# A change to a kernel

A Trainium2 kernel in Tile. Each change is traced through the code before it is run; then its result is given, and at the end why.

## The inputs

From the reference program:

~~~python
kernel_name = 'mk_seq_preln_d1_jaxref_r8_9670b2'
~~~

The reference program's inputs, by name, type and shape:

~~~text
L0_attn_x: float32 [16, 256, 128]
L0_attn_Wq: float32 [128, 128]
L0_attn_Wk: float32 [128, 128]
L0_attn_Wv: float32 [128, 128]
L0_attn_Wo: float32 [128, 128]
L0_ffn_Wqkv: float32 [6, 128, 3072]
L0_ffn_q_scale: float32 [6, 64]
L0_ffn_k_scale: float32 [6, 64]
L0_ffn_Wo: float32 [6, 1024, 128]
L0_ffn_ln_g: float32 [6, 128]
L0_ffn_ln_b: float32 [6, 128]
L0_ffn_W1: float32 [6, 128, 682]
L0_ffn_b1: float32 [6, 682]
L0_ffn_W2: float32 [6, 341, 128]
L0_ffn_b2: float32 [6, 128]
~~~

## The kernel

This version passes the check below.

~~~python
from contextlib import ExitStack
import concourse.bass as bass
import concourse.tile as tile
from concourse import mybir
from concourse._compat import with_exitstack
F32 = mybir.dt.float32
BF16 = mybir.dt.bfloat16
I32 = mybir.dt.int32
AF = mybir.ActivationFunctionType
ALU = mybir.AluOpType
AX = mybir.AxisListType
PSUM = bass.MemoryType.PSUM
NSEQ, S, E = 16, 256, 128
DEPTH = 6
HEADS = 16
DH = 64
INNER = HEADS * DH
NCH = INNER // 128
NG = HEADS // 4
WIN = 32
DI = 341
DI_PARTS = [(0, 128), (128, 128), (256, 85)]
NEG = -1.0e30
NEG2 = -(2.0**80)
C_ID, C_CEN, C_BLK, C_MEAN, C_POW = 0, 128, 256, 320, 321
C_CAUS, C_ONE, C_MASK = 325, 1349, 1350
C_ALL = 2374
V_G, V_B, V_B2, V_B1, V_QK = 0, 1, 2, 3, 9
V_ALL = 13
@with_exitstack
def tile_transformer(
    ctx: ExitStack,
    tc: tile.TileContext,
    x: bass.AP,
    wq: bass.AP,
    wk: bass.AP,
    wv: bass.AP,
    wo: bass.AP,
    f_wqkv: bass.AP,
    f_wo: bass.AP,
    f_w1: bass.AP,
    f_w2: bass.AP,
    f_vecs: bass.AP,
    consts: bass.AP,
    tables: bass.AP,
    out: bass.AP,
):
    nc = tc.nc
    P = 128
    const = ctx.enter_context(tc.tile_pool(name="const", bufs=1))
    cst = const.tile([P, C_CAUS], F32, name="cst")
    nc.sync.dma_start(cst, consts[:, 0:C_CAUS])
    ident = cst[:, C_ID : C_ID + 128]
    center = cst[:, C_CEN : C_CEN + 128]
    blk = [cst[:, C_BLK + 32 * k : C_BLK + 32 * k + 32] for k in range(2)]
    mean1 = cst[:, C_MEAN : C_MEAN + 1]
    mhalf = cst[:, C_POW : C_POW + 4]
    vecs = const.tile([P, DEPTH, V_ALL], F32, name="vecs")
    ident_b = const.tile([P, P], BF16, name="ident_b")
    nc.vector.tensor_copy(ident_b, ident)
    mask_b = const.tile([P, 2, 512], BF16, name="mask_b")
    qks = const.tile([P, DEPTH, 2, 2], F32, name="qks")
    yT = [const.tile([P, 2 * S], F32, name=f"yT_{b}") for b in range(NSEQ // 2)]
    def rsqrt(dst, src):
        n = dst.shape[-1]
        nc.gpsimd.tensor_tensor(dst, src, mhalf[:, :n], ALU.pow)
    last = {}
    engines = {e.engine for e in (nc.tensor, nc.vector, nc.scalar, nc.gpsimd)}
    def in_order(traced, pinned):
        for i in nc.cur_bb.bb.instructions[traced:]:
            if i.engine not in engines:
                continue
            if pinned and i.engine in last:
                tc.add_manual_dep(
                    i,
                    last[i.engine],
                    mybir.DependencyInfo(mybir.DependencyClass.NoSync, mybir.DependencyReason.DATA),
                    reason="in_order",
                )
            last[i.engine] = i.name
    with ExitStack() as st:
        wpool = st.enter_context(tc.tile_pool(name="w1", bufs=1))
        p4 = st.enter_context(tc.tile_pool(name="s1p4", bufs=4))
        p2 = st.enter_context(tc.tile_pool(name="s1p2", bufs=2))
        epool = st.enter_context(tc.tile_pool(name="w1e", bufs=1))
        e2 = st.enter_context(tc.tile_pool(name="s1e2", bufs=2))
        e3 = st.enter_context(tc.tile_pool(name="s1e3", bufs=3))
        ps_a = st.enter_context(tc.tile_pool(name="ps_a", bufs=6, space=PSUM))
        ps_b = st.enter_context(tc.tile_pool(name="ps_b", bufs=2, space=PSUM))
        def psum_b(name):
            return ps_b.tile([P, 512], F32, tag="b", name=name)
        x1 = [wpool.tile([P, 2, E], F32, name=f"x1_{s}") for s in range(NSEQ)]
        nc.sync.dma_start(x1[0], x[0].rearrange("(t p) e -> p t e", p=P))
        cst1 = epool.tile([P, C_ALL - C_CAUS], F32, name="cst1")
        nc.sync.dma_start(cst1, consts[:, C_CAUS:])
        one8 = cst1[:, C_ONE - C_CAUS : C_ONE - C_CAUS + 1]
        causal_b = epool.tile([P, 2, 4, P], BF16, name="causal_b")
        nc.vector.tensor_copy(causal_b, cst1[:, 0:1024].rearrange("p (a r n) -> p a r n", a=2, r=4))
        wq_sb = epool.tile([P, 512], F32, name="wq_sb")
        wk_sb = epool.tile([P, 512], F32, name="wk_sb")
        wv_sb = wpool.tile([P, E], F32, name="wv_sb")
        wo_sb = wpool.tile([P, E], F32, name="wo_sb")
        nc.scalar.dma_start(wq_sb, wq)
        nc.scalar.dma_start(wk_sb, wk)
        nc.scalar.dma_start(wv_sb, wv)
        nc.scalar.dma_start(wo_sb, wo)
        for s in range(1, NSEQ):
            nc.sync.dma_start(x1[s], x[s].rearrange("(t p) e -> p t e", p=P))
        nc.scalar.dma_start(vecs, f_vecs)
        for k in range(2):
            for half in range(2):
                for quarter in range(4):
                    r = 32 * quarter
                    col = V_QK + 2 * k + (half + quarter) % 2
                    nc.gpsimd.tensor_copy(qks[r : r + 32, :, k, half], vecs[r : r + 32, :, col])
        nc.gpsimd.tensor_copy(
            mask_b.rearrange("p a n -> p (a n)"), cst1[:, C_MASK - C_CAUS : C_MASK - C_CAUS + 1024]
        )
        vaug = [wpool.tile([P, 2, 16, 32], F32, name=f"vaug_{i}") for i in range(3)]
        for va in vaug:
            nc.gpsimd.memset(va, 0.0)
            nc.gpsimd.memset(va[:, :, :, 8:9], 1.0)
        tops = [epool.tile([P, 2, 4, 4, 32], F32, name=f"tops_{i}") for i in range(2)]
        for m in tops:
            nc.gpsimd.memset(m, 0.0)
        xns1, xnT1, q4s, k4s, q5s, exs1, o1s, ons, oTs, part = ({} for _ in range(10))
        def normed(s, tag):
            src = x1[s]
            stats = p4.tile([P, 2, 6], F32, tag="stats", name=f"st_{tag}{s}")
            mv = p4.tile([P, 2, 2], F32, tag="mv", name=f"mv_{tag}{s}")
            for t in range(2):
                nc.vector.bn_stats(stats[:, t, :], src[:, t, :])
                nc.vector.bn_aggr(mv[:, t, :], stats[:, t, :])
            var = p4.tile([P, 2], F32, tag="var", name=f"var_{tag}{s}")
            nc.vector.tensor_scalar(var, mv[:, :, 1], 1e-5, None, ALU.add)
            rstd = p4.tile([P, 2], F32, tag="rstd", name=f"rstd_{tag}{s}")
            rsqrt(rstd, var)
            xn = p2.tile([P, 2, E], F32, tag=f"xn{tag}", name=f"xn_{tag}{s}")
            for t in range(2):
                nc.gpsimd.tensor_scalar(
                    xn[:, t, :], src[:, t, :], mv[:, t, 0:1], rstd[:, t : t + 1], ALU.subtract, ALU.mult
                )
            xns1[s, tag] = xn
        def turned(s, tag):
            xn = xns1.pop((s, tag))
            if tag == "a":
                dst = xnT1[s] = p2.tile([P, S], F32, tag="xnT", name=f"xnT_{s}")
            else:
                dst = yT[s // 2][:, (s % 2) * S : (s % 2 + 1) * S]
            ps = psum_b(f"lnT_{tag}{s}")
            for t in range(2):
                nc.tensor.transpose(ps[:, t * P : (t + 1) * P], xn[:, t, :], ident)
            if tag == "a":
                nc.vector.tensor_copy(dst, ps[:, :S])
            else:
                nc.scalar.copy(dst, ps[:, :S])
        def project_qk(s, of_q):
            if of_q:
                dst = q4s[s] = e2.tile([P, 4, S], F32, tag="q4", name=f"q4_{s}")
            else:
                dst = k4s[s] = e3.tile([P, 4, S], F32, tag="k4", name=f"k4_{s}")
            w = wq_sb if of_q else wk_sb
            for gg in range(2):
                ps = psum_b(f"qk1_{s}").rearrange("p (g n) -> p g n", g=2)
                for g in range(2):
                    c = (2 * gg + g) * P
                    nc.tensor.matmul(ps[:, g, :], w[:, c : c + P], xnT1[s], start=True, stop=True)
                d = dst[:, 2 * gg : 2 * gg + 2]
                if of_q:
                    nc.scalar.copy(d, ps)
                else:
                    nc.vector.tensor_scalar(d, ps, one8, None, ALU.add)
        def project_v1(s):
            xnT = xnT1.pop(s)
            ps = psum_b(f"v1_{s}")
            for t in range(2):
                nc.tensor.matmul(ps[:, t * P : (t + 1) * P], xnT[:, t * P : (t + 1) * P], wv_sb, start=True, stop=True)
            nc.scalar.copy(
                vaug[s % 3][:, :, :, 0:8], ps[:, :S].rearrange("p (t h d) -> p t h d", t=2, d=8)
            )
        BLOCKS = ((0, 0), (1, 0), (1, 1))
        def round_of(name, down, across, a, b, masked):
            ps = [ps_a.tile([P, 512], F32, tag="a", name=f"{name}_{i}") for i in range(4)]
            if masked is not None:
                for r in range(4):
                    for i in range(4):
                        row = slice(32 * i, 32 * i + 32)
                        nc.tensor.matmul(
                            ps[i][32 * r : 32 * r + 32, :],
                            ident_b[row, row],
                            causal_b[row, masked, r].unsqueeze(1).to_broadcast([32, 4, P]),
                            start=True, stop=False, skip_group_check=True,
                        )
            for g in range(4):
                for i in range(4):
                    r = slice(32 * i, 32 * i + 32)
                    nc.tensor.matmul(
                        ps[i][:, g * P : (g + 1) * P],
                        a[r, g, down * P : (down + 1) * P],
                        b[r, g, across * P : (across + 1) * P],
                        start=masked is None,
                        stop=True,
                        skip_group_check=True,
                    )
            return ps
        def largest(s, rd):
            top = tops[s % 2]
            bq, bk = BLOCKS[rd]
            ps = round_of(f"sc1_{s}_{rd}", bq, bk, q4s[s], k4s[s], 0 if bq == bk else None)
            if rd:
                part[rd] = p2.tile([P, 4, 4], F32, tag=f"part{rd}", name=f"part_{s}_{rd}")
            for i in range(4):
                dst = part[rd][:, i, :] if rd else top[:, 0, :, i, 8]
                nc.vector.tensor_reduce(dst, ps[i].rearrange("p (g n) -> p g n", g=4), AX.X, ALU.max)
            if rd == 2:
                nc.vector.tensor_tensor(
                    top[:, 1, :, :, 8].rearrange("p g i -> p i g"), part[1], part[2], ALU.max
                )
        def lower(s):
            q4 = q4s.pop(s)
            q5 = q5s[s] = e2.tile([P, 4, S], F32, tag="q5", name=f"q5_{s}")
            for gg in range(2):
                ps = psum_b(f"mT_{s}_{gg}").rearrange("p (g n) -> p g n", g=2)
                for g in range(2):
                    for t in range(2):
                        nc.tensor.transpose(
                            ps[:, g, t * P : (t + 1) * P],
                            tops[s % 2][:, t, 2 * gg + g].rearrange("p i d -> p (i d)"),
                            ident,
                        )
                h = slice(2 * gg, 2 * gg + 2)
                nc.vector.tensor_tensor(q5[:, h], q4[:, h], ps, ALU.subtract)
        def weights(s, rd):
            bq, bk = BLOCKS[rd]
            ps = round_of(f"st1_{s}_{rd}", bk, bq, k4s[s], q5s[s], 1 if bq == bk else None)
            ex = exs1[s, rd] = p2.tile([P, 4, 4, P], F32, tag=f"ex1{rd}", name=f"ex1_{s}_{rd}")
            for i in range(4):
                nc.scalar.activation(
                    ex[:, i].rearrange("p g n -> p (g n)"), ps[i], AF.Exp, scale=float(8.0**-0.5)
                )
        def values(s, gg):
            va = vaug[s % 3]
            if gg == 0:
                o1s[s] = p2.tile([P, 4, S], F32, tag="o1", name=f"o1_{s}")
            ps = psum_b(f"po1_{s}_{gg}").rearrange("p (g n) -> p g n", g=2)
            for g in range(2):
                for rd, (bq, bk) in enumerate(BLOCKS):
                    for i in range(4):
                        nc.tensor.matmul(
                            ps[32 * i : 32 * i + 32, g, bq * P : (bq + 1) * P],
                            va[:, bk, 8 * gg + 4 * g + i, :],
                            exs1[s, rd][:, i, 2 * gg + g, :],
                            start=(bk == 0),
                            stop=(bk == bq),
                            skip_group_check=True,
                        )
            nc.scalar.copy(o1s[s][:, 2 * gg : 2 * gg + 2, :], ps)
        def divide(s):
            o_ = o1s.pop(s)
            on_ = ons[s] = p2.tile([P, 2, 16, 8], F32, tag="on", name=f"on_{s}")
            for t in range(2):
                ps = psum_b(f"ot1_{s}_{t}")
                for g in range(4):
                    nc.tensor.transpose(ps[:, g * P : (g + 1) * P], o_[:, g, t * P : (t + 1) * P], ident)
                ps = ps.rearrange("p (h d) -> p h d", d=32)
                rec = p4.tile([P, 16], F32, tag="rec1", name=f"rec1_{s}_{t}")
                nc.vector.reciprocal(rec, ps[:, :, 8])
                nc.vector.tensor_tensor(
                    on_[:, t], ps[:, :, 0:8], rec.unsqueeze(2).to_broadcast([P, 16, 8]), ALU.mult
                )
        def join(s):
            on_ = ons.pop(s)
            oT = oTs[s] = p2.tile([P, S], F32, tag="oT1", name=f"oT1_{s}")
            ps = psum_b(f"oT1_{s}")
            for t in range(2):
                nc.tensor.transpose(
                    ps[:, t * P : (t + 1) * P], on_[:, t].rearrange("p h d -> p (h d)"), ident
                )
            nc.scalar.copy(oT, ps[:, :S])
        def finish(s):
            oT = oTs.pop(s)
            ps = psum_b(f"pr1_{s}")
            for t in range(2):
                c = slice(t * P, (t + 1) * P)
                nc.tensor.matmul(ps[:, c], oT[:, c], wo_sb, start=True, stop=True)
            nc.vector.tensor_tensor(
                x1[s], ps[:, :S].rearrange("p (t e) -> p t e", t=2), x1[s], ALU.add
            )
            nc.sync.dma_start(out[s].rearrange("(t p) e -> p t e", p=P), x1[s])
        def on(s, f, *a):
            if 0 <= s < NSEQ:
                f(s, *a)
        for s in range(-3, NSEQ + 3):
            traced = len(nc.cur_bb.bb.instructions)
            on(s, largest, 0)
            on(s - 2, values, 0)
            on(s - 2, values, 1)
            on(s - 1, weights, 0)
            on(s - 2, divide)
            on(s + 2, turned, "a")
            on(s - 3, normed, "b")
            on(s, largest, 1)
            on(s + 1, project_qk, True)
            on(s - 1, weights, 1)
            on(s + 1, project_qk, False)
            on(s + 3, normed, "a")
            on(s, largest, 2)
            on(s + 1, project_v1)
            on(s - 2, join)
            on(s - 3, turned, "b")
            on(s - 1, weights, 2)
            on(s, lower)
            on(s - 2, finish)
            in_order(traced, True)
    with ExitStack() as st:
        p4 = st.enter_context(tc.tile_pool(name="p4", bufs=4))
        wpool = st.enter_context(tc.tile_pool(name="w2", bufs=1))
        p1 = st.enter_context(tc.tile_pool(name="p1", bufs=1))
        p2 = st.enter_context(tc.tile_pool(name="p2", bufs=2))
        p3 = st.enter_context(tc.tile_pool(name="p3", bufs=3))
        e2 = st.enter_context(tc.tile_pool(name="e2", bufs=2))
        e6 = st.enter_context(tc.tile_pool(name="e6", bufs=6))
        f5 = st.enter_context(tc.tile_pool(name="f5", bufs=5))
        f4 = st.enter_context(tc.tile_pool(name="f4", bufs=4))
        f2 = st.enter_context(tc.tile_pool(name="f2", bufs=2))
        fpool = st.enter_context(tc.tile_pool(name="f1", bufs=1))
        ps_o = st.enter_context(tc.tile_pool(name="ps_o", bufs=4, space=PSUM))
        ps_s = st.enter_context(tc.tile_pool(name="ps_s", bufs=2, space=PSUM))
        def psum2(name):
            return ps_s.tile([P, 2, 512], F32, tag="s", name=name)
        def psum1(name):
            return ps_o.tile([P, 512], F32, tag="o", name=name)
        vn = [wpool.tile([P, 2, NG, 2, DH], F32, name=f"vn_{u}") for u in range(2)]
        vs = [wpool.tile([P, 2, NG, 2, DH], F32, name=f"vs_{u}") for u in range(2)]
        def block(r, h):
            return 4 * (r // 2) + 2 * h + r % 2
        W = {}
        def load_qk(l, g):
            w = fpool.tile([P, 2, 2, P], F32, tag=f"wqk{g}", name=f"wqk_{l}_{g}")
            src = f_wqkv[l][:, : 2 * INNER].rearrange("p (k h t d) -> p k t h d", k=2, t=2, d=32)
            for k in range(2):
                for t in range(2):
                    nc.sync.dma_start(
                        w[:, k, t, :].rearrange("p (i d) -> p i d", d=32), src[:, k, t, 4 * g : 4 * g + 4, :]
                    )
            W["qk", g] = w
        def load_tables(l):
            ab = f2.tile([P, 2, 2, 2, S], F32, tag="ab", name=f"ab_{l}")
            nc.sync.dma_start(ab.rearrange("p k f t n -> p (k f t) n"), tables)
            for k in range(2):
                nc.gpsimd.tensor_tensor(
                    ab[:, k],
                    ab[:, k],
                    qks[:, l, k, :].unsqueeze(1).unsqueeze(3).to_broadcast([P, 2, 2, S]),
                    ALU.mult,
                )
            W["ab", l] = ab
        def load_v(l):
            W["v"] = wpool.tile([P, 2, NG, 2, DH], F32, tag="wv", name=f"wv_{l}")
            src = f_wqkv[l][:, 2 * INNER :].rearrange("p (g u y) -> p u g y", g=NG, u=2)
            for u in range(2):
                nc.sync.dma_start(W["v"][:, u].rearrange("p g x d -> p g (x d)"), src[:, u])
        def load_out(l):
            w = wpool.tile([P, 2, 4, E], F32, tag="wout", name=f"wout_{l}")
            for x in range(2):
                for g in range(2):
                    nc.sync.dma_start(
                        w[64 * x : 64 * x + 64, g],
                        f_wo[l].rearrange("(g x i d) e -> g x d i e", g=2, x=2, i=4, d=DH)[g, x],
                    )
            W["out"] = w
        def load_glu(l):
            w1 = wpool.tile([P, 2 * DI], F32, tag="w1", name=f"w1_{l}")
            nc.sync.dma_start(w1, f_w1[l])
            w2 = wpool.tile([P, 3, E], F32, tag="w2", name=f"w2_{l}")
            for i, (a, n) in enumerate(DI_PARTS):
                nc.sync.dma_start(w2[:n, i, :], f_w2[l][a : a + n, :])
            W["1"], W["2"] = w1, w2
        xs, sq2s, t12s, sq, tq, us, rn, kbs, ao, sims, exs, aTs, pos, xns, hs = ({} for _ in range(15))
        def shifted(dst, s):
            y = yT[s // 2][:, (s % 2) * S : (s % 2 + 1) * S]
            nc.gpsimd.tensor_copy(dst[0:64, :], y[0:64, :])
            nc.gpsimd.memset(dst[64:128, 0:1], 0.0)
            nc.gpsimd.tensor_copy(dst[64:128, 1:S], y[64:128, 0 : S - 1])
        def shift(n):
            xs[n] = f4.tile([P, S], F32, tag="xs", name=f"xs_{n}")
            shifted(xs[n], n % NSEQ)
        def proj_qk(n, g, k):
            l, s = divmod(n, NSEQ)
            if s == 0 and k == 0:
                load_qk(l, g)
                if g == 0:
                    load_tables(l)
            if k == 0:
                sq2s[n, g] = e2.tile([P, 2, 2, S], F32, tag="sq2", name=f"sq2_{n}_{g}")
                t12s[n, g] = e2.tile([P, 2, 2, 2, S], F32, tag="t12", name=f"t12_{n}_{g}")
            sq2, t12 = sq2s[n, g], t12s[n, g]
            ps = psum1(f"qk_{n}_{g}_{k}")
            for t in range(2):
                nc.tensor.matmul(ps[:, t * S : t * S + S], W["qk", g][:, k, t, :], xs[n], start=True, stop=True)
            nc.scalar.activation(sq2[:, k].rearrange("p t n -> p (t n)"), ps, AF.Square)
            nc.vector.tensor_tensor(
                t12[:, k].rearrange("p f t n -> p f (t n)"),
                ps.unsqueeze(1).to_broadcast([P, 2, 2 * S]),
                W["ab", l][:, k].rearrange("p f t n -> p f (t n)"),
                ALU.mult,
            )
            if k == 1:
                sq[n, g] = f5.tile([P, 2, S], F32, tag="sq", name=f"sq_{n}_{g}")
                tq[n, g] = e6.tile([P, 2, 2, S], F32, tag="tq", name=f"tq_{n}_{g}")
                nc.gpsimd.tensor_tensor(sq[n, g], sq2[:, :, 0, :], sq2[:, :, 1, :], ALU.add)
                for t in range(2):
                    nc.gpsimd.tensor_tensor(tq[n, g][:, t], t12[:, :, 0, t, :], t12[:, :, 1, 1 - t, :], ALU.add)
        def norms(n):
            ps = psum1(f"n_{n}")
            for k in range(2):
                for g in range(NG):
                    nc.tensor.matmul(
                        ps[32 * g : 32 * g + 32, :S], blk[k], sq[n, g][:, k], start=(k == 0), stop=(k == 1)
                    )
            n2 = p2.tile([P, 2, 2, 64], F32, tag="n2", name=f"n2_{n}")
            nc.scalar.copy(n2, ps[:, :S].rearrange("p (a h m) -> p h a m", a=2, h=2))
            return n2
        def roots(n, n2):
            ps = psum1(f"nT_{n}").rearrange("p (h g m) -> p h g m", h=4, g=4)
            for h in range(2):
                nc.tensor.transpose(
                    ps[:, h].rearrange("p g m -> p (g m)"), n2[:, h].rearrange("p a m -> p (a m)"), ident
                )
            x = p2.tile([P, 2, NG, 8], F32, tag="nx", name=f"nx_{n}")
            nc.vector.tensor_scalar(x, ps[:, 0:2, :, 0:8], 1e-24, None, ALU.max)
            y = p3.tile([P, 2, NG, 8], F32, tag="rn", name=f"rn_{n}")
            x_, y_ = (v.rearrange("p h g m -> p (h g m)") for v in (x, y))
            nc.vector.tensor_scalar(y_.bitcast(I32), x_.bitcast(I32), -0.5, 1597463007.0, ALU.mult, ALU.add)
            for _ in range(3):
                z = p4.tile([P, 64], F32, tag="nz", name=f"nz_{n}")
                nc.vector.tensor_tensor(z, x_, y_, ALU.mult)
                nc.vector.scalar_tensor_tensor(z, z, -0.5, y_, ALU.mult, ALU.mult)
                nc.vector.scalar_tensor_tensor(y_, z, 1.5, y_, ALU.add, ALU.mult)
            rn[n] = y
            kb = p1.tile([P, 2, NG, P], F32, tag="kb", name=f"kb_{n}")
            nc.gpsimd.tensor_copy(
                kb.rearrange("p h g (i d) -> p (h g) i d", d=32),
                y.rearrange("p h g m -> p (h g) m")[:, :, 4:8].unsqueeze(3).to_broadcast([P, 8, 4, 32]),
            )
            kbs[n] = kb
        def spread_k(n, j):
            ps = bcs[n, j] = psum1(f"bc_{n}_{j}").rearrange("p (g n) -> p g n", g=2)
            for g in range(2):
                for h in range(2):
                    nc.tensor.transpose(
                        ps[:, g].rearrange("p (a h m) -> p h a m", a=2, h=2)[:, h], kbs[n][:, h, 2 * j + g, :], ident
                    )
        def norm_k(n, j):
            if j == 0:
                for u in range(2):
                    us[n, u] = p3.tile([P, NG, 2, S], F32, tag="us", name=f"us_{n}_{u}")
            ps = bcs.pop((n, j))
            for a in range(2):
                g = 2 * j + a
                t4 = tq.pop((n, g))
                k = t4[:, :, 1]
                nc.vector.tensor_tensor(k, k, ps[:, a].unsqueeze(1).to_broadcast([P, 2, S]), ALU.mult)
                for u in range(2):
                    nc.sync.dma_start(us[n, u][:, g], t4[64 * u : 64 * u + 64])
        def proj_v(n, u, c):
            l, s = divmod(n, NSEQ)
            if u == 0 and c == 0 and s == 0:
                load_v(l)
            ps = psum1(f"v_{n}_{u}_{c}")
            nc.tensor.matmul(
                ps, xs[n][:, P * c : P * c + P], W["v"][:, u].rearrange("p g x d -> p (g x d)"), start=True, stop=True
            )
            v, w = vn[u], vs[u]
            if n == 0 and c == 0:
                nc.gpsimd.memset(w[0:WIN, 0], 0.0)
            nc.scalar.copy(v[:, c].rearrange("p g x d -> p (g x d)"), ps)
            nc.sync.dma_start(w[WIN:P, c], v[0 : P - WIN, c])
            if c == 0:
                nc.sync.dma_start(w[0:WIN, 1], v[P - WIN : P, 0])
        def masks(n, u):
            ps = sims[n, u] = psum2(f"sim_{n}_{u}")
            for r in range(4):
                for x in range(2):
                    w = 2 * x + r % 2
                    row = slice(32 * w, 32 * w + 32)
                    nc.tensor.matmul(
                        ps[WIN * r : WIN * r + WIN, x, :],
                        ident_b[row, row],
                        mask_b[row, 0 if r == 0 else 1, :],
                        start=True,
                        stop=False,
                        skip_group_check=True,
                    )
        def sim(n, u, g):
            ps, qk = sims[n, u], us[n, u]
            for h in range(2):
                for r in range(4):
                    c = block(r, h)
                    first = WIN if c == 0 else 0
                    col = 128 * g + 64 * h
                    for x in range(2):
                        part = slice(64 * x, 64 * x + 64)
                        nc.tensor.matmul(
                            ps[WIN * r : WIN * r + WIN, x, col + first : col + 64],
                            qk[part, g, 0, WIN * c : WIN * c + WIN],
                            qk[part, g, 1, WIN * (c - 1) + first : WIN * (c + 1)],
                            start=False,
                            stop=True,
                            skip_group_check=True,
                        )
        def soften(n, i):
            ps = sims[n, i // 2][:, i % 2]
            sm = p3.tile([P, NG, 2, 64], F32, tag="sm", name=f"sm_{n}_{i}")
            nc.vector.tensor_tensor(
                sm,
                ps.rearrange("p (g h k) -> p g h k", g=NG, h=2),
                rn[n].rearrange("p h g m -> p g h m")[:, :, :, i].unsqueeze(3).to_broadcast([P, NG, 2, 64]),
                ALU.mult,
            )
            seg = sm.rearrange("p g h k -> p (g h) k")
            mx = p4.tile([P, 8], F32, tag="mx", name=f"mx_{n}_{i}")
            nc.vector.tensor_reduce(mx, seg, AX.X, ALU.max)
            nc.gpsimd.tensor_tensor(seg, seg, mx.unsqueeze(2).to_broadcast([P, 8, 64]), ALU.subtract)
            sms[n, i] = sm
        def power(n, i):
            sm = sms.pop((n, i))
            ex = p4.tile([P, NG, P], F32, tag="ex", name=f"ex_{n}_{i}")
            nc.scalar.activation(ex.rearrange("p g k -> p (g k)"), sm.rearrange("p g h k -> p (g h k)"), AF.Exp)
            exs[n, i] = ex
        def share(n, i):
            seg = exs[n, i].rearrange("p g (h k) -> p (g h) k", h=2)
            rec = p4.tile([P, 8], F32, tag="rec", name=f"rec_{n}_{i}")
            nc.vector.tensor_reduce(rec, seg, AX.X, ALU.add)
            nc.vector.reciprocal(rec, rec)
            on = nc.vector if i == 1 else nc.gpsimd
            on.tensor_tensor(seg, seg, rec.unsqueeze(2).to_broadcast([P, 8, 64]), ALU.mult)
        def attn_T(n, i):
            ex = exs.pop((n, i))
            ps = psum1(f"aT_{n}_{i}").rearrange("p (g n) -> p g n", g=NG)
            for g in range(NG):
                nc.tensor.transpose(ps[:, g, :], ex[:, g], ident)
            aT = p3.tile([P, NG, P], F32, tag="aT", name=f"aT_{n}_{i}")
            nc.scalar.copy(aT, ps)
            aTs[n, i] = aT
        def attn_v(n, i):
            aT = aTs.pop((n, i))
            u, x = divmod(i, 2)
            if x == 0:
                pos[n, u] = psum2(f"po_{n}_{u}").rearrange("p h (x g m) -> p h x g m", x=2, g=2)
                ao[n, u] = p1.tile([P, 2, 2, 2, P], F32, tag=f"ao{u}", name=f"ao_{n}_{u}")
            po = pos[n, u]
            for g in range(2):
                for r in range(4):
                    v = (vs, vn)[r % 2][u]
                    for y in range(2):
                        for h in range(2):
                            nc.tensor.matmul(
                                po[DH * y : DH * y + DH, h, x, g, WIN * r : WIN * r + WIN],
                                v[64 * h : 64 * h + 64, r // 2, 2 * g + y, x, :],
                                aT[64 * h : 64 * h + 64, 2 * g + y, WIN * r : WIN * r + WIN],
                                start=True,
                                stop=True,
                                skip_group_check=True,
                            )
            nc.scalar.copy(ao[n, u][:, x], po[:, :, x])
        def project_out(n, u):
            l, s = divmod(n, NSEQ)
            if s == 0 and u == 0:
                load_out(l)
            a = ao.pop((n, u))
            ps = psum1(f"wo_{n}_{u}")
            for j in range(4):
                g, x = divmod(j, 2)
                nc.tensor.matmul(
                    ps[:, :S].rearrange("p (h m) -> p h m", h=2), W["out"][:, g, 2 * u + x, :], a[:, x, :, g, :],
                    start=(j == 0), stop=(j == 3)
                )
            y = yT[s // 2][:, (s % 2) * S : (s % 2 + 1) * S].rearrange("p (a h m) -> p h a m", a=2, h=2)
            nc.vector.tensor_tensor(y, ps[:, :S].rearrange("p (h a m) -> p h a m", h=2, a=2), y, ALU.add)
        x2s, bcs, sms = {}, {}, {}
        def glu_shift(m):
            b = m % 8
            x2 = x2s[m] = p1.tile([P, 2 * S], F32, tag="gl", name=f"x2_{m}")
            for i in range(2):
                shifted(x2[:, i * S : (i + 1) * S], 2 * b + i)
        def glu_center(m):
            x2 = x2s.pop(m)
            ps = psum1(f"cen_{m}")
            nc.tensor.matmul(ps, center, x2, start=True, stop=True)
            sq2 = p1.tile([P, 2 * S], F32, tag="h1", name=f"fsq_{m}")
            nc.scalar.activation(sq2, ps, AF.Square)
            xc = p1.tile([P, 2 * S], F32, tag="h2", name=f"xc_{m}")
            nc.scalar.copy(xc, ps)
            xns[m] = sq2, xc
        def glu_var(m):
            sq2, xc = xns[m]
            pv = psum1(f"pv_{m}")
            for t in range(4):
                nc.tensor.matmul(pv[:, t : t + 1], sq2[:, t * P : (t + 1) * P], mean1, start=True, stop=True)
            var = p4.tile([P, 4], F32, tag="var", name=f"var_{m}")
            nc.vector.tensor_scalar(var, pv[:, :4], 1e-5, None, ALU.add)
            rstd = p4.tile([P, 4], F32, tag="rstd", name=f"rstd_{m}")
            rsqrt(rstd, var)
            xns[m] = rstd, xc
        def glu_norm(m):
            l = m // 8
            rstd, xc = xns[m]
            ps = psum1(f"rs_{m}")
            for t in range(4):
                nc.tensor.matmul(
                    ps[:, t * P : (t + 1) * P],
                    rstd[:, t : t + 1].to_broadcast([P, P]),
                    ident,
                    start=True,
                    stop=True,
                    is_transpose=True,
                )
            xn = p1.tile([P, 2 * S], F32, tag="xn", name=f"xn_{m}")
            nc.vector.tensor_tensor(xn, ps, xc, ALU.mult)
            nc.gpsimd.tensor_scalar(xn, xn, vecs[:, l, V_G : V_G + 1], vecs[:, l, V_B : V_B + 1], ALU.mult, ALU.add)
            xns[m] = xn
        def glu_part(mm, i):
            l = mm // 8
            if mm % 8 == 0 and i == 0:
                load_glu(l)
            xn = xns[mm]
            a, m = DI_PARTS[i]
            pg, ph = psum1(f"hg_{mm}_{i}"), psum1(f"ha_{mm}_{i}")
            nc.tensor.matmul(pg[:m], W["1"][:, DI + a : DI + a + m], xn, start=True, stop=True)
            nc.tensor.matmul(ph[:m], W["1"][:, a : a + m], xn, start=True, stop=True)
            g = p1.tile([P, 2 * S], F32, tag="gl", name=f"g_{mm}_{i}")
            nc.scalar.activation(g[:m], pg[:m], AF.Gelu, bias=vecs[:m, l, V_B1 + 3 + i : V_B1 + 4 + i])
            h = p1.tile([P, 2 * S], F32, tag=f"h{i}", name=f"h_{mm}_{i}")
            nc.vector.scalar_tensor_tensor(
                h[:m], ph[:m], vecs[:m, l, V_B1 + i : V_B1 + i + 1], g[:m], ALU.add, ALU.mult
            )
            hs[mm, i] = h
        def glu_out(mm):
            l, b = divmod(mm, 8)
            ps = psum1(f"w2_{mm}")
            for i, (a, m) in enumerate(DI_PARTS):
                nc.tensor.matmul(ps, W["2"][:m, i, :], hs[mm, i][:m], start=(i == 0), stop=(i == 2))
            nc.vector.scalar_tensor_tensor(yT[b], ps, vecs[:, l, V_B2 : V_B2 + 1], yT[b], ALU.add, ALU.add)
        def leave(s):
            ps = psum1(f"fin_{s}")
            for t in range(2):
                c0 = (s % 2) * S + t * P
                nc.tensor.transpose(ps[:, t * P : (t + 1) * P], yT[s // 2][:, c0 : c0 + P], ident)
            res = p2.tile([P, 2, E], F32, tag="res", name=f"res_{s}")
            nc.sync.dma_start(res, out[s].rearrange("(t p) e -> p t e", p=P))
            nc.vector.tensor_tensor(res, ps[:, :S].rearrange("p (t e) -> p t e", t=2), res, ALU.add)
            nc.sync.dma_start(out[s].rearrange("(t p) e -> p t e", p=P), res)
        N = DEPTH * NSEQ
        def has(n):
            return 0 <= n < N
        def do(n, f, *a):
            if has(n):
                f(n, *a)
        n2s = {}
        def sums(n):
            n2s[n] = norms(n)
        def half(n, u):
            even = n % 2 == 0
            m = n // 2 - 1 if even else (n - 3) // 2
            glu = lambda m: 0 <= m < N // 2
            i, j = 2 * u, 2 * u + 1
            b, bu = (n, 0) if u else (n - 1, 1)
            bi, bj = 2 * bu, 2 * bu + 1
            do(b, share, bi)
            do(b, share, bj)
            do(n, sim, u, 0)
            do(n, sim, u, 1)
            for k in range(2):
                do(n + 2, proj_qk, i, k)
            if u == 0:
                do(n + 1, sums)
            else:
                do(n + 1, spread_k, 1)
                do(n + 1, norm_k, 1)
                if not even and glu(m):
                    glu_norm(m)
            do(n, sim, u, 2)
            do(n, sim, u, 3)
            do(n, soften, i)
            do(n, soften, j)
            do(n - 1, project_out, u)
            if u:
                do(n + 3, shift)
                if even and glu(m):
                    glu_shift(m)
            elif has(n + 1):
                roots(n + 1, n2s.pop(n + 1))
            do(b, attn_T, bi)
            do(b, attn_T, bj)
            do(n, proj_v, u, 0)
            do(b, attn_v, bi)
            if not even and u == 0 and glu(m):
                glu_center(m)
            do(n + 2, proj_qk, j, 0)
            if even and u == 0 and glu(m - 1):
                glu_part(m - 1, 2)
            if not even and glu(m):
                if u == 0:
                    glu_var(m)
                else:
                    glu_part(m, 0)
                    glu_part(m, 1)
            do(n + 2, proj_qk, j, 1)
            if u == 0:
                do(n + 1, spread_k, 0)
                do(n + 1, norm_k, 0)
            do(n, power, i)
            do(n, power, j)
            do(b, attn_v, bj)
            do(*((n, masks, 1) if u == 0 else (n + 1, masks, 0)))
            if even and u and glu(m - 1):
                glu_out(m - 1)
                if m - 1 >= (DEPTH - 1) * 8:
                    leave(2 * ((m - 1) % 8))
                    leave(2 * ((m - 1) % 8) + 1)
            do(n, proj_v, u, 1)
        do(0, shift)
        last.clear()
        for n in range(-2, N + 3):
            for u in range(2):
                traced = len(nc.cur_bb.bb.instructions)
                half(n, u)
                in_order(traced, 0 <= n < N)
def _constants():
    import numpy as np
    c = np.zeros((128, C_ALL), np.float32)
    c[:, C_ID : C_ID + 128] = np.eye(128, dtype=np.float32)
    c[:, C_CEN : C_CEN + 128] = np.eye(128, dtype=np.float32) - np.float32(1 / 128)
    tri = np.where(np.arange(128)[None, :] > np.arange(128)[:, None], NEG, 0.0)
    tri = np.stack([tri, tri.T]).reshape(2, 4, 32, 128).transpose(2, 0, 1, 3).reshape(32, 1024)
    c[:, C_CAUS : C_CAUS + 1024] = np.tile(tri, (4, 1))
    q, k = np.arange(WIN)[:, None], np.arange(2 * WIN)[None, :]
    m = np.where((q + WIN - k >= 0) & (q + WIN - k <= WIN), 0.0, NEG2).astype(np.float32)
    mask = np.zeros((4, WIN, 2, 4, 2, 2 * WIN), np.float32)
    mask[:] = m[None, :, None, None, None, :]
    mask[:, :, 0, :, 0, :WIN] = NEG2
    c[:, C_MASK : C_MASK + 1024] = mask.reshape(128, 1024)
    for i in range(4):
        for part in range(2):
            c[32 * i : 32 * i + 32, C_BLK + 32 * part + 4 * part + i] = 1.0
    c[:, C_MEAN] = 1 / 128
    for i in range(4):
        c[32 * i + 8, C_ONE] = 1.0
    c[:, C_POW : C_POW + 4] = -0.5
    half = np.arange(0, DH, 2, dtype=np.float32)
    inv_freq = np.float32(1.0) / np.float32(10000.0) ** (half / np.float32(DH))
    t = np.arange(S, dtype=np.float32)
    freqs = t[:, None] * inv_freq[None, :]
    base = (half + np.float32(0.4 * DH)) / np.float32(1.4 * DH)
    power = (t - S // 2) / np.float32(16)
    scale = base[None, :] ** power[:, None]
    i = np.arange(128) % 32
    cos, sin, sc = np.cos(freqs).T[i], np.sin(freqs).T[i], scale.T[i]
    qc, qs, kc, ks = 8 * cos * sc, 8 * sin * sc, cos / sc, sin / sc
    tables = np.stack([qc, qc, qs, -qs, kc, kc, ks, -ks], 1).astype(np.float32)
    return c, np.ascontiguousarray(tables)
def kernel(**inputs):
    import numpy as np
    import concourse.bacc as bacc
    from concourse.bass_utils import run_bass_kernel_spmd
    a = {k: np.asarray(v) for k, v in inputs.items()}
    def heads_apart(w):
        p = np.zeros((E, 16, 32), w.dtype)
        p[:, :, :8] = w.T.reshape(E, 16, 8)
        return p.reshape(E, 512)
    vecs = np.zeros((128, DEPTH, V_ALL), np.float32)
    vecs[:, :, V_G] = a["L0_ffn_ln_g"].T
    vecs[:, :, V_B] = a["L0_ffn_ln_b"].T
    vecs[:, :, V_B2] = a["L0_ffn_b2"].T
    b1 = a["L0_ffn_b1"]
    for part in range(2):
        for i, (o, n) in enumerate(DI_PARTS):
            vecs[:n, :, V_B1 + 3 * part + i] = b1[:, part * DI + o : part * DI + o + n].T
    feat = np.arange(128) % 64
    turned = (feat + 32) % 64
    for i, (name, idx) in enumerate((("q", feat), ("q", turned), ("k", feat), ("k", turned))):
        vecs[:, :, V_QK + i] = a[f"L0_ffn_{name}_scale"][:, idx].T
    consts, tables = _constants()
    arrays = {
        "x": a["L0_attn_x"],
        "wq": heads_apart(a["L0_attn_Wq"]),
        "wk": heads_apart(a["L0_attn_Wk"]),
        "wv": a["L0_attn_Wv"].T,
        "wo": a["L0_attn_Wo"].T,
        "f_wqkv": a["L0_ffn_Wqkv"],
        "f_wo": a["L0_ffn_Wo"],
        "f_w1": a["L0_ffn_W1"],
        "f_w2": a["L0_ffn_W2"],
        "f_vecs": vecs,
        "consts": consts,
        "tables": tables,
    }
    nc = bacc.Bacc("TRN2", target_bir_lowering=False, num_devices=1)
    in_map, args = {}, []
    for name, v in arrays.items():
        v = np.ascontiguousarray(v)
        in_map[f"in_{name}_dram"] = v
        args.append(nc.dram_tensor(f"in_{name}_dram", v.shape, F32, kind="ExternalInput").ap())
    args.append(nc.dram_tensor("out_0_dram", (NSEQ, S, E), F32, kind="ExternalOutput").ap())
    with tile.TileContext(nc) as tc:
        tile_transformer(tc, *args)
    r = run_bass_kernel_spmd(nc, [in_map], core_ids=[0])
    return r.results[0]["out_0_dram"]
~~~

## The check

Each version is built for the chip and then run in the instruction-level simulator with its race detector on. The run must end, and the outputs must be finite and agree with the reference within bounds. A version can fail by a data race, a semaphore race, a deadlock, NaN or inf, wrong values, a read of memory that it has not written, or a refusal by the build. The simulator fills memory that was never written with NaN and refuses most reads of bytes that still belong to an earlier tile. Tile gives a tile its slot at its first write; tiles of one tag take their slots in the order in which the code first writes them, while other ready work may be reordered; a deadlock over slots is found when the kernel is built.

## Change 1, to the kernel above

~~~diff
--- before.py
+++ after.py
@@ -64,6 +64,12 @@
     def rsqrt(dst, src):
         n = dst.shape[-1]
         nc.gpsimd.tensor_tensor(dst, src, mhalf[:, :n], ALU.pow)
+    def newton(y, x, z):
+        nc.vector.tensor_scalar(y.bitcast(I32), x.bitcast(I32), -0.5, 1597463007.0, ALU.mult, ALU.add)
+        for _ in range(3):
+            nc.vector.tensor_tensor(z, x, y, ALU.mult)
+            nc.vector.scalar_tensor_tensor(z, z, -0.5, y, ALU.mult, ALU.mult)
+            nc.vector.scalar_tensor_tensor(y, z, 1.5, y, ALU.add, ALU.mult)
     last = {}
     engines = {e.engine for e in (nc.tensor, nc.vector, nc.scalar, nc.gpsimd)}
     def in_order(traced, pinned):
@@ -134,10 +140,14 @@
             var = p4.tile([P, 2], F32, tag="var", name=f"var_{tag}{s}")
             nc.vector.tensor_scalar(var, mv[:, :, 1], 1e-5, None, ALU.add)
             rstd = p4.tile([P, 2], F32, tag="rstd", name=f"rstd_{tag}{s}")
-            rsqrt(rstd, var)
             xn = p2.tile([P, 2, E], F32, tag=f"xn{tag}", name=f"xn_{tag}{s}")
+            last_ones = tag == "b" and s >= NSEQ - 3
+            if last_ones:
+                newton(rstd, var, p4.tile([P, 2], F32, tag="rz", name=f"rz_{s}"))
+            else:
+                rsqrt(rstd, var)
             for t in range(2):
-                nc.gpsimd.tensor_scalar(
+                (nc.vector if last_ones else nc.gpsimd).tensor_scalar(
                     xn[:, t, :], src[:, t, :], mv[:, t, 0:1], rstd[:, t : t + 1], ALU.subtract, ALU.mult
                 )
             xns1[s, tag] = xn
@@ -431,12 +441,7 @@
             nc.vector.tensor_scalar(x, ps[:, 0:2, :, 0:8], 1e-24, None, ALU.max)
             y = p3.tile([P, 2, NG, 8], F32, tag="rn", name=f"rn_{n}")
             x_, y_ = (v.rearrange("p h g m -> p (h g m)") for v in (x, y))
-            nc.vector.tensor_scalar(y_.bitcast(I32), x_.bitcast(I32), -0.5, 1597463007.0, ALU.mult, ALU.add)
-            for _ in range(3):
-                z = p4.tile([P, 64], F32, tag="nz", name=f"nz_{n}")
-                nc.vector.tensor_tensor(z, x_, y_, ALU.mult)
-                nc.vector.scalar_tensor_tensor(z, z, -0.5, y_, ALU.mult, ALU.mult)
-                nc.vector.scalar_tensor_tensor(y_, z, 1.5, y_, ALU.add, ALU.mult)
+            newton(y_, x_, p4.tile([P, 64], F32, tag="nz", name=f"nz_{n}"))
             rn[n] = y
             kb = p1.tile([P, 2, NG, P], F32, tag="kb", name=f"kb_{n}")
             nc.gpsimd.tensor_copy(
@@ -579,35 +584,42 @@
             y = yT[s // 2][:, (s % 2) * S : (s % 2 + 1) * S].rearrange("p (a h m) -> p h a m", a=2, h=2)
             nc.vector.tensor_tensor(y, ps[:, :S].rearrange("p (h a m) -> p h a m", h=2, a=2), y, ALU.add)
         x2s, bcs, sms = {}, {}, {}
+        def which(m):
+            if isinstance(m, tuple):
+                return m[0] // 8, m[0] % 8, m[1] * S, S, f"{m[0]}_{m[1]}"
+            return m // 8, m % 8, 0, 2 * S, str(m)
         def glu_shift(m):
-            b = m % 8
-            x2 = x2s[m] = p1.tile([P, 2 * S], F32, tag="gl", name=f"x2_{m}")
-            for i in range(2):
-                shifted(x2[:, i * S : (i + 1) * S], 2 * b + i)
+            _, b, c0, w, name = which(m)
+            x2 = x2s[m] = p1.tile([P, 2 * S], F32, tag="gl", name=f"x2_{name}")[:, :w]
+            for i in range(w // S):
+                shifted(x2[:, i * S : (i + 1) * S], 2 * b + c0 // S + i)
         def glu_center(m):
             x2 = x2s.pop(m)
-            ps = psum1(f"cen_{m}")
+            _, _, _, w, name = which(m)
+            ps = psum1(f"cen_{name}")[:, :w]
             nc.tensor.matmul(ps, center, x2, start=True, stop=True)
-            sq2 = p1.tile([P, 2 * S], F32, tag="h1", name=f"fsq_{m}")
+            sq2 = p1.tile([P, 2 * S], F32, tag="h1", name=f"fsq_{name}")[:, :w]
             nc.scalar.activation(sq2, ps, AF.Square)
-            xc = p1.tile([P, 2 * S], F32, tag="h2", name=f"xc_{m}")
+            xc = p1.tile([P, 2 * S], F32, tag="h2", name=f"xc_{name}")[:, :w]
             nc.scalar.copy(xc, ps)
             xns[m] = sq2, xc
         def glu_var(m):
             sq2, xc = xns[m]
-            pv = psum1(f"pv_{m}")
-            for t in range(4):
+            _, _, _, w, name = which(m)
+            nt = w // P
+            pv = psum1(f"pv_{name}")
+            for t in range(nt):
                 nc.tensor.matmul(pv[:, t : t + 1], sq2[:, t * P : (t + 1) * P], mean1, start=True, stop=True)
-            var = p4.tile([P, 4], F32, tag="var", name=f"var_{m}")
-            nc.vector.tensor_scalar(var, pv[:, :4], 1e-5, None, ALU.add)
-            rstd = p4.tile([P, 4], F32, tag="rstd", name=f"rstd_{m}")
+            var = p4.tile([P, 4], F32, tag="var", name=f"var_{name}")[:, :nt]
+            nc.vector.tensor_scalar(var, pv[:, :nt], 1e-5, None, ALU.add)
+            rstd = p4.tile([P, 4], F32, tag="rstd", name=f"rstd_{name}")[:, :nt]
             rsqrt(rstd, var)
             xns[m] = rstd, xc
         def glu_norm(m):
-            l = m // 8
+            l, _, _, w, name = which(m)
             rstd, xc = xns[m]
-            ps = psum1(f"rs_{m}")
-            for t in range(4):
+            ps = psum1(f"rs_{name}")[:, :w]
+            for t in range(w // P):
                 nc.tensor.matmul(
                     ps[:, t * P : (t + 1) * P],
                     rstd[:, t : t + 1].to_broadcast([P, P]),
@@ -616,32 +628,42 @@
                     stop=True,
                     is_transpose=True,
                 )
-            xn = p1.tile([P, 2 * S], F32, tag="xn", name=f"xn_{m}")
+            xn = p1.tile([P, 2 * S], F32, tag="xn", name=f"xn_{name}")[:, :w]
             nc.vector.tensor_tensor(xn, ps, xc, ALU.mult)
             nc.gpsimd.tensor_scalar(xn, xn, vecs[:, l, V_G : V_G + 1], vecs[:, l, V_B : V_B + 1], ALU.mult, ALU.add)
             xns[m] = xn
         def glu_part(mm, i):
-            l = mm // 8
-            if mm % 8 == 0 and i == 0:
+            l, b, _, w, name = which(mm)
+            if b == 0 and i == 0:
                 load_glu(l)
             xn = xns[mm]
             a, m = DI_PARTS[i]
-            pg, ph = psum1(f"hg_{mm}_{i}"), psum1(f"ha_{mm}_{i}")
+            pg, ph = psum1(f"hg_{name}_{i}")[:, :w], psum1(f"ha_{name}_{i}")[:, :w]
             nc.tensor.matmul(pg[:m], W["1"][:, DI + a : DI + a + m], xn, start=True, stop=True)
             nc.tensor.matmul(ph[:m], W["1"][:, a : a + m], xn, start=True, stop=True)
-            g = p1.tile([P, 2 * S], F32, tag="gl", name=f"g_{mm}_{i}")
+            g = p1.tile([P, 2 * S], F32, tag="gl", name=f"g_{name}_{i}")[:, :w]
             nc.scalar.activation(g[:m], pg[:m], AF.Gelu, bias=vecs[:m, l, V_B1 + 3 + i : V_B1 + 4 + i])
-            h = p1.tile([P, 2 * S], F32, tag=f"h{i}", name=f"h_{mm}_{i}")
+            h = p1.tile([P, 2 * S], F32, tag=f"h{i}", name=f"h_{name}_{i}")[:, :w]
             nc.vector.scalar_tensor_tensor(
                 h[:m], ph[:m], vecs[:m, l, V_B1 + i : V_B1 + i + 1], g[:m], ALU.add, ALU.mult
             )
             hs[mm, i] = h
         def glu_out(mm):
-            l, b = divmod(mm, 8)
-            ps = psum1(f"w2_{mm}")
+            l, b, c0, w, name = which(mm)
+            ps = psum1(f"w2_{name}")[:, :w]
             for i, (a, m) in enumerate(DI_PARTS):
                 nc.tensor.matmul(ps, W["2"][:m, i, :], hs[mm, i][:m], start=(i == 0), stop=(i == 2))
-            nc.vector.scalar_tensor_tensor(yT[b], ps, vecs[:, l, V_B2 : V_B2 + 1], yT[b], ALU.add, ALU.add)
+            y = yT[b][:, c0 : c0 + w]
+            nc.vector.scalar_tensor_tensor(y, ps, vecs[:, l, V_B2 : V_B2 + 1], y, ALU.add, ALU.add)
+        def glu_all(m):
+            glu_shift(m)
+            glu_center(m)
+            glu_var(m)
+            glu_norm(m)
+            for i in range(3):
+                glu_part(m, i)
+            glu_out(m)
+            leave(2 * (m[0] % 8) + m[1])
         def leave(s):
             ps = psum1(f"fin_{s}")
             for t in range(2):
@@ -663,7 +685,7 @@
         def half(n, u):
             even = n % 2 == 0
             m = n // 2 - 1 if even else (n - 3) // 2
-            glu = lambda m: 0 <= m < N // 2
+            glu = lambda m: 0 <= m < N // 2 - 1
             i, j = 2 * u, 2 * u + 1
             b, bu = (n, 0) if u else (n - 1, 1)
             bi, bj = 2 * bu, 2 * bu + 1
@@ -685,6 +707,8 @@
             do(n, soften, i)
             do(n, soften, j)
             do(n - 1, project_out, u)
+            if n == N:
+                glu_all((N // 2 - 1, u))
             if u:
                 do(n + 3, shift)
                 if even and glu(m):
@@ -695,6 +719,9 @@
             do(b, attn_T, bj)
             do(n, proj_v, u, 0)
             do(b, attn_v, bi)
+            if n == N - 1 and u:
+                do(n, power, i)
+                do(n, power, j)
             if not even and u == 0 and glu(m):
                 glu_center(m)
             do(n + 2, proj_qk, j, 0)
@@ -710,8 +737,9 @@
             if u == 0:
                 do(n + 1, spread_k, 0)
                 do(n + 1, norm_k, 0)
-            do(n, power, i)
-            do(n, power, j)
+            if n < N - 1 or u == 0:
+                do(n, power, i)
+                do(n, power, j)
             do(b, attn_v, bj)
             do(*((n, masks, 1) if u == 0 else (n + 1, masks, 0)))
             if even and u and glu(m - 1):
@@ -726,7 +754,7 @@
             for u in range(2):
                 traced = len(nc.cur_bb.bb.instructions)
                 half(n, u)
-                in_order(traced, 0 <= n < N)
+                in_order(traced, -1 <= n < N)
 def _constants():
     import numpy as np
     c = np.zeros((128, C_ALL), np.float32)
~~~

### Trace

1. The hunks, in diff order.
 - `newton(y, x, z)`: new vector helper. It takes one z tile where each of the three trips used to take its own.
 - `normed`: for tag "b" and s >= 13, `newton` and `nc.vector.tensor_scalar` replace the gpsimd pow and gpsimd scaling. New tag "rz" in p4, [P,2].
 - `roots`: calls `newton`, with one "nz" tile.
 - `which`, `glu_shift`, `glu_center`, `glu_var`, `glu_norm`, `glu_part`, `glu_out`: accept a tuple (m, half) of width S. Tags are unchanged: "gl", "h0", "h1", "h2", "xn" in p1 (bufs=1), "o" in PSUM (bufs=4).
 - `glu_all`: runs a whole half GLU, then `leave`.
 - `glu` bound: `m < N // 2 - 1`, that is m <= 46.
 - `half`: `glu_all((47, u))` at n == 96, after `project_out`. `power` is moved earlier for n = 95, u = 1.
 - `in_order`: pinned from n = -1.

2. `newton`. The seed line writes y through an I32 bitcast. Then z = x*y, z = (-0.5 z)*y, y = (z+1.5)*y, three times. This is the removed arithmetic. Could the single z tile go wrong on its second trip? `nc.vector.tensor_tensor(z, x, y, ALU.mult)` overwrites all of z after its last reader on the same engine. The Trainium skill's VectorE page warns that a same-engine read-after-write needs a wait. These accesses are all on tile memory, and Tile creates waits from its record of them. The arithmetic and ordering close.

3. `normed`. With s from -3 to 18, `on(s - 3, normed, "b")` hits sequences 13, 14, 15 at s = 16, 17, 18. `var` [P,2] is written before `newton` and `rstd` is written by its seed. z is written before it is read. The scaling uses two [P,1] fp32 pointer scalars, `mv[:, t, 0:1]` and `rstd[:, t : t + 1]`, of one dtype, which satisfies the VectorE scalar rule. Sequence 13's `x1` was updated by `finish(13)` at s = 15. `xn` is read by `turned(.., "b")` later in the same trip. Does pinning vector order make a cycle? The pins follow trace order, every producer precedes its reader there, and in each tag that `normed` uses the earlier tile on the slot needed has its last reader traced before the new tile's first write. "rz" costs 128 bytes a partition, so no space sum is needed. Closed.

4. `roots`. `y_` and `x_` are [P,64] views and z is [P,64]. Shapes agree with the old calls.

5. Tuple indexing. `which((47, 0))` gives l = 5, b = 7, c0 = 0, w = 256, name "47_0". `which((47, 1))` gives c0 = 256. `glu_shift` calls `shifted(x2[:, 0:256], 14)` and then, for half 1, `shifted(..., 15)`. `glu_var` makes nt = 2 columns and `rsqrt` takes `mhalf[:, :2]`. `glu_norm` transposes 2 blocks. `glu_part` has b = 7, so no reload, and `W["1"]` still belongs to layer 5. `glu_out` updates `yT[7][:, c0 : c0 + 256]`. `leave(2 * 7 + u)` gives 14 and 15. Each index is right.

6. Are the attention results ready? At n = 96, u = 0, `project_out(95, 0)` has been traced, and both halves of `project_out(94, ·)` came at n = 95. Sequence 14 is complete. At n = 96, u = 1, `project_out(95, 1)` is traced just before `glu_all((47, 1))`. Sequence 15 is complete.

7. The end of the ordinary pipeline, m = 46, by hand.
 - n = 94, u = 1: `glu_shift(46)`.
 - n = 95, u = 0, m = (95-3)//2 = 46: `glu_center(46)`, `glu_var(46)`.
 - n = 95, u = 1: `glu_norm(46)` writes xn_46 (tag "xn"). `glu_part(46, 0)` writes h_46_0 (tag "h0"). `glu_part(46, 1)` writes h_46_1 (tag "h1").
 - n = 96, u = 0, m = 47: `if even and u == 0 and glu(m - 1)` gives glu(46), true, so `glu_part(46, 2)` is traced. It reads xn_46 and writes g_46_2 ("gl") and h_46_2 ("h2").
 - n = 96, u = 1: `glu_out(46)` reads h_46_0, h_46_1 and h_46_2.

8. Where does `glu_all((47, 0))` fall in that list? The line `if n == N: glu_all((N // 2 - 1, u))` sits after `do(n - 1, project_out, u)`. `glu_part(m - 1, 2)` comes further down in the same `half(96, 0)`. So the whole of (47, 0) is traced while xn_46, h_46_0 and h_46_1 still have readers to come. All their tags have one buffer.

9. Can the scheduler escape by running m = 46 first? `in_order(traced, -1 <= n < N)` is unpinned at n = 96, so engine order is free. The order of first writes within a tag is not free. In tag "h2" the code writes xc_47_0, then h_47_0_2, then h_46_2. In tag "h1" it writes h_46_1, then fsq_47_0, then h_47_0_1.
 - fsq_47_0 needs the "h1" slot, so h_46_1 must be released. Its last reader is the matmul in `glu_out(46)`.
 - `glu_out(46)` also reads h_46_2, which needs the "h2" slot after xc_47_0 and h_47_0_2.
 - xc_47_0 is released only after `glu_norm((47, 0))` executes `nc.vector.tensor_tensor(xn, ps, xc, ALU.mult)`. Its `ps` comes from rstd, and rstd comes from `glu_var`, which reads fsq_47_0.
 So fsq_47_0 waits for h_46_1, then `glu_out(46)`, then h_46_2, then xc_47_0, then fsq_47_0. The cycle is closed, with no dependence on timing.

10. A second cycle confirms it. xn_47_0 needs xn_46 released, which needs the matmuls of `glu_part(46, 2)`. Those write hg_46_2 and ha_46_2 in tag "o", traced after hg_47_0_0. That tile's first write reads xn_47_0.

11. Did the base version have this overlap? There `glu_shift(47)` came at n = 96, u = 1 and touched only "gl", after g_46_2. `glu_center(47)` came at n = 97, after `glu_out(46)`. Each tag's earlier tile was finished first, so only the new placement creates the cycle.

12. Remaining places. The moved `power(95, 2)` and `power(95, 3)` follow `soften` in the same half, which fills `sms`. `share(95, 2)` comes at n = 96. The "ex" tag has 4 buffers, and ex_95_0 and ex_95_1 are already read by `attn_T`. The guard `n < N - 1 or u == 0` prevents a second pop. Pinning n = -1 follows trace order, where projections and roots precede their readers as in later trips. Nothing found there.

13. Weighing. Arithmetic, indices and operand legality hold. The certain fault is `glu_all((47, 0))` claiming the single slots of "h1" and "xn" while m = 46 still has `glu_part(46, 2)` and `glu_out(46)` to run. Those in turn stand behind (47, 0) in "h2", "gl" and "o". No schedule satisfies both orders, so the forecast is a slot deadlock found when the kernel is built, before any value is computed.

Verdict before the run: it deadlocks (chance of passing: 3 in 100).

### Result

The version deadlocked.

~~~text
DeadlockException: Deadlock detected!
Tile res_12_58245 (needed by I-58246, InstDMACopy from kernel.py::673) is waiting for a slot of tag 'res' of pool 'p2' (bufs=2); all of that tag's slots are held by res_14_58078, res_15_58233.
Tile fsq_47_0_58029 (needed by I-58030, InstActivation from kernel.py::602) is waiting for a slot of tag 'h1' of pool 'p1' (bufs=1); all of that tag's slots are held by h_46_1_57970.
If the tiles on a line above must be live at the same time, raise bufs= for their tag or give some of them another tag.
  line 834, in kernel: with tile.TileContext(nc) as tc:
~~~

## Trying a fix

Step 9 found this: `fsq_47_0` waits for "h1", held by `h_46_1`. The `res_12` line is its companion: `leave(12)` follows `leave(14)` and `leave(15)`, both stuck behind `fsq_47_0`. A repair must trace the rest of m = 46 before `glu_all((47, 0))`, keeping the early half GLUs.

~~~diff
--- before.py
+++ after.py
@@ -709,4 +709,9 @@
             do(n - 1, project_out, u)
             if n == N:
+                if u == 0:
+                    glu_part(m - 1, 2)
+                    glu_out(m - 1)
+                    leave(2 * ((m - 1) % 8))
+                    leave(2 * ((m - 1) % 8) + 1)
                 glu_all((N // 2 - 1, u))
             if u:
@@ -726,5 +731,5 @@
                 glu_center(m)
             do(n + 2, proj_qk, j, 0)
-            if even and u == 0 and glu(m - 1):
+            if n < N and even and u == 0 and glu(m - 1):
                 glu_part(m - 1, 2)
             if not even and glu(m):
@@ -743,5 +748,5 @@
             do(b, attn_v, bj)
             do(*((n, masks, 1) if u == 0 else (n + 1, masks, 0)))
-            if even and u and glu(m - 1):
+            if n < N and even and u and glu(m - 1):
                 glu_out(m - 1)
                 if m - 1 >= (DEPTH - 1) * 8:
~~~

At n = 96 `h_46_2` and `glu_out(46)` now precede every tile of (47, 0), so "h1", "h2", "xn", "gl", "o" and "res" are each emptied in trace order. The `n < N` guards prevent a second run of m = 46. No tile or space is added. What remains is a fault hidden by the deadlock, in the Newton steps or the earlier pins; tracing them found none, so a pass is likely. Chance of passing: 90 in 100.

The patched version passed the check.

The run confirms that tracing the rest of m = 46 before `glu_all((47, 0))` lets the build finish and the check pass; the patched version was not run on a chip. The three hunks ran together, so none is proven alone. The patch cures the fault. It gives up starting (47, 0) straight after `project_out(95, 0)` in the trace. The end of `half(96, 0)`, with `glu_out(46)` ahead of it, would be another place for the call. The sentence above that a repair must trace the rest of m = 46 first is too strong. More buffers or other tags for the tiles on every cycle, the remedy that the message names, could also break the wait if the space allows; that was not tried.

## Why change 1 failed

The rule that decides the case comes from the statement of the check: Tile gives a slot at the first write, and tiles of one tag take slots in code order. A free engine order does not change that order. Before the change, m = 46 reached `glu_out(46)` before the centering of m = 47 was traced, so the one-slot tags passed from one item to the next without a cycle.

On a chip. The build stops while the instructions are being ordered, so no program exists and nothing reaches a chip.

The trace in hindsight. The forecast before the first run was right, and step 9 decided it. The result settles the question of step 9: leaving n = 96 unpinned did not let m = 46 run first. The second cycle, in step 10, through xn_46 and tag "o", follows from the code but is not named by the message; the patched version lacks it, because `glu_part(46, 2)` is traced before `glu_all((47, 0))`. The trace did not mention tag "res", where res_14 and res_15 stand ahead of res_12. The passing run gives no sign against the arithmetic, indices and moved `power` calls closed in steps 2 to 6 and 12.

To carry over. When a whole stage chain is moved earlier in a software pipeline, list for each tag the first writes in code order beside its number of buffers. Then check that no tile of the moved chain waits for a slot whose release depends, directly or through other tiles, on a tile that itself waits for the moved chain. A tag with several buffers can be part of such a cycle too, as "o" is in step 10.
